# A change to a kernel

A Trainium2 kernel in raw Bass. Each change is traced through the code before it is run; then its result is given, and at the end why.

## The inputs

From the reference program:

~~~python
kernel_name = 'mk_metaformer_d1_conv_nhwc512_r4_15d77f'
_drawn_inputs = setup_inputs
def setup_inputs(seed: int=0):
    np.random.seed(seed)
    _w = jnp.asarray
    def _rec_inputs():
        import jax
        import jax.numpy as jnp
        _gk = jax.random.key(seed)
        x = -0.000125 + 0.9999 * jax.random.normal(jax.random.fold_in(_gk, 1), (16, 16, 16, 128), jnp.float32)
        return x
    x = _rec_inputs()
    def _L0_conv_setup():
        import jax, jax.numpy as jnp
        import numpy as np
        GROUPS = 8
        STRIDES = (1, 1)
        DILATION = (1, 1)
        key = jax.random.key(seed)
        k1, k2, k3 = jax.random.split(key, 3)
        inputs = jax.random.normal(k1, (16, 16, 16, 128), dtype=jnp.float32)
        kernel = jax.random.normal(k2, (3, 3, 128 // GROUPS, 128), dtype=jnp.float32) * 0.05
        bias = jax.random.normal(k3, (128,), dtype=jnp.float32) * 0.05
        return {'inputs': inputs, 'kernel': kernel, 'bias': bias}
    _L0_conv_all = _L0_conv_setup()
    _L0_conv_in = {k: v for k, v in _L0_conv_all.items() if k in ('kernel', 'bias')}
    del _L0_conv_all
    def _L0_ffn_setup():
        import jax, jax.numpy as jnp
        import numpy as np
        B, S, D, H, E, K = (2, 512, 128, 256, 8, 2)
        def _moe(x, router_w, w_gate, w_up, w_down):
            bsz, seq, d = x.shape
            flat = x.reshape(-1, d)
            logits = flat @ router_w.T
            topk_vals, topk_idx = jax.lax.top_k(logits, K)
            topk_w = jax.nn.softmax(topk_vals, axis=-1)
            s = flat.shape[0]
            dense_w = jnp.zeros((s, E), dtype=flat.dtype).at[jnp.arange(s)[:, None], topk_idx].add(topk_w)
            g = jnp.einsum('sd,edh->esh', flat, w_gate)
            u = jnp.einsum('sd,edh->esh', flat, w_up)
            y = jnp.einsum('esh,ehd->esd', jax.nn.silu(g) * u, w_down)
            out = jnp.einsum('esd,se->sd', y, dense_w)
            return out.reshape(bsz, seq, d)
        key = jax.random.key(seed)
        k1, k2, k3, k4, k5 = jax.random.split(key, 5)
        return {'x': jax.random.normal(k1, (B, S, D), dtype=jnp.float32), 'router_w': jax.random.normal(k2, (E, D), dtype=jnp.float32) * D ** (-0.5), 'w_gate': jax.random.normal(k3, (E, D, H), dtype=jnp.float32) * D ** (-0.5), 'w_up': jax.random.normal(k4, (E, D, H), dtype=jnp.float32) * D ** (-0.5), 'w_down': jax.random.normal(k5, (E, H, D), dtype=jnp.float32) * H ** (-0.5)}
    _L0_ffn_all = _L0_ffn_setup()
    _L0_ffn_in = {k: v for k, v in _L0_ffn_all.items() if k in ('router_w', 'w_gate', 'w_up', 'w_down')}
    del _L0_ffn_all
    return {'x': x, 'L0_conv_kernel': _L0_conv_in['kernel'], 'L0_conv_bias': _L0_conv_in['bias'], 'L0_ffn_router_w': _L0_ffn_in['router_w'], 'L0_ffn_w_gate': _L0_ffn_in['w_gate'], 'L0_ffn_w_up': _L0_ffn_in['w_up'], 'L0_ffn_w_down': _L0_ffn_in['w_down']}
def setup_inputs(seed=0):
    import zlib
    import numpy as np
    out = dict(_drawn_inputs(seed))
    spreads = {}
    factors = {}
    for name, (base, spread) in spreads.items():
        noise = np.random.default_rng([zlib.crc32(name.encode()), seed]).standard_normal(out[name].shape)
        drawn = base * np.exp(spread * noise) if base else spread * noise
        out[name] = jnp.asarray(drawn.astype(out[name].dtype))
    for name, factor in factors.items():
        out[name] = (out[name] * factor).astype(out[name].dtype)
    return out
~~~

## The kernel

This version passes the check below. Parts that the changes do not touch are left out, as marked.

~~~python
from contextlib import ExitStack
import numpy as np
import concourse.bass as bass
from concourse import mybir
ALU = mybir.AluOpType
ACT = mybir.ActivationFunctionType
AX = mybir.AxisListType
F32 = mybir.dt.float32
F32R = mybir.dt.float32r
F16 = mybir.dt.float16
U32 = mybir.dt.uint32
I32 = mybir.dt.int32
P = 128
IMG, HH, WW = 2, 16, 16
PAIRS = HH // 2
N = IMG * HH * WW
TT = N // P
CHUNKS = 8
TOK = CHUNKS * N
E = 8
H = 256
GROUPS = 8
GC = P // GROUPS
CH = 2
HC = P // CH
HG = GROUPS // CH
BANDS = 2 * 3
EPS_CONV, EPS_FFN = 1e-6, 1e-5
BATCHES = [(n, n + 1) for n in range(CHUNKS)]
LAST = len(BATCHES) - 1
BATCH_OF = [b for b, (c0, c1) in enumerate(BATCHES) for _ in range(c0, c1)]
PARTS = [(0, 4), (4, 7), (7, 8)]
PIECE = [4, 4, 2]
BT = max(c1 - c0 for c0, c1 in BATCHES) * TT
NT = [(c1 - c0) * TT for c0, c1 in PARTS]
GOFF = [c0 * N for c0, c1 in PARTS]
PIECES = [(g, i, i + PIECE[g]) for g in range(len(PARTS)) for i in range(0, NT[g], PIECE[g])]
FIRST_PIECE = [sum(p[0] < g for p in PIECES) for g in range(len(PARTS) + 1)]
YT0 = [0, 0, NT[1]]
CAP = TOK + P
FULL = -(-(2 * NT[0] * P - E * (P - 1)) // P) // 2 * 2
TILES = [FULL, 2 * CHUNKS * TT + E - 1 - FULL]
SLOTS = [(t + 1) // 2 for t in TILES]
FIRST = [sum(SLOTS[:r]) for r in range(len(TILES))]
UNITS = sum(SLOTS)
ROUND_OF_UNIT = [r for r, c in enumerate(SLOTS) for _ in range(c)]
COUNT = [min(2, TILES[r] - 2 * (u - FIRST[r])) for u, r in enumerate(ROUND_OF_UNIT)]
LAST_UNIT = [(2 * sum(NT[:g + 1]) + E - 2) // 2 for g in range(len(PARTS))]
SEGS = len(PARTS) * E
X_GROUPS = [(0, 1), (1, 2), (2, 4), (4, 6), (6, 8)]
POOL_GROUPS, POOL_BATCHES = 3, 1
EARLY = 4
DVE_PADS = 2
ROW = P + 3
ID, WEIGHT, RSTD = P, P + 1, P + 2
WROW = 2 * 2 * H + 2 * P
RING = 10
YB = 10
NOWHERE = 1 << 20
ADD_UNIT = 31
MAGIC = 1597463007.0
ROUNDER = 12582912.0
NEWTON_STEPS = 10
def metaformer_moe(nc, x_rows, x_cols, conv_k, conv_b, router, gate_up_w, down_w, out):
    zs = nc.dram_tensor("zs", [E * CAP + P, ROW], F32, kind="Internal").ap()
    yb = nc.dram_tensor("yb", [2 * TOK, P], F32, kind="Internal").ap()
    with ExitStack() as ctx:
        def sb(name, shape, dt=F32):
            return ctx.enter_context(nc.sbuf_tensor(name, shape, dt))
        def sem(name):
            return ctx.enter_context(nc.semaphore(name))
        ident = sb("ident", [P, P])
        centre = sb("centre", [P, P])
        ones, upper = sb("ones", [P, P], F16), sb("upper", [P, P], F16)
        expert_id = sb("expert_id", [P, E])
        ecap, estep = sb("ecap", [P, E]), sb("estep", [P, len(PARTS), E])
        tri = sb("tri", [P, SEGS, SEGS])
        tile_id, tile_row = sb("tile_id", [P, 1]), sb("tile_row", [P, 1])
        neghalf = sb("neghalf", [P, 4 * TT])
        half = sb("half", [P, 2])
        nulls = sb("nulls", [P, ROW])
        ck = sb("ck", [P, CH * BANDS * 2, GC])
        own8 = sb("own8", [P, GROUPS, GC])
        own = sb("own", [P, HG, GC])
        ckw = sb("ckw", [P, CH * BANDS, P])
        bias = sb("bias", [P, CH])
        rwT, rwc = sb("rwT", [P, E]), sb("rwc", [P, E])
        spare = sb("spare", [P, max(E * 2 * H, 2 * max(NT) * P)])
        ew = spare[:, 0:E * 2 * H].rearrange("p (e c) -> p e c", e=E)
        yt = spare[:, 0:2 * max(NT) * P].rearrange("p (k t c) -> p k t c", k=2, c=P)
        wall = sb("wall", [P, E * WROW], F32R)
        wall3 = wall[:].rearrange("p (e c) -> p e c", e=E)
        rows = sb("rows", [P, 2, CHUNKS * TT, ROW])
        xt = rows[:, 0, :, 0:P]
        xc = sb("xc", [P, CHUNKS, N])
        xn = [sb(f"xn{b}", [P, CH * IMG, P]) for b in range(2)]
        pad = [sb(f"pad{b}", [P, CH * IMG, PAIRS + 1, WW + 2]) for b in range(2)]
        relu = [sb(f"relu{b}", [P, N]) for b in range(2)]
        bn1, bn2 = sb("bn1", [P, TT, 6]), sb("bn2", [P, TT, 6])
        mv1, mv2 = sb("mv1", [P, CHUNKS * TT, 2]), sb("mv2", [P, CHUNKS * TT, 2])
        ve1, ve2 = sb("ve1", [P, CHUNKS * TT]), sb("ve2", [P, CHUNKS * TT])
        rstd1, rstd2 = sb("rstd1", [P, CHUNKS * TT]), sb("rstd2", [P, CHUNKS * TT])
        nmr1 = sb("nmr1", [P, CHUNKS * TT])
        guess = [sb(f"guess{b}", [P, 4 * TT]) for b in range(2)]
        square, scaled = sb("square", [P, 4 * TT]), sb("scaled", [P, 4 * TT])
        sorted_l = sb("sorted_l", [P, BT, E])
        sorted_e = sb("sorted_e", [P, BT, E], U32)
        oh = sb("oh", [P, 2, BT, E])
        mask = sb("mask", [P, BT + 1, E], F16)
        held_sum = sb("held_sum", [P, E])
        passed = sb("passed", [P, len(BATCHES), E], F16)
        gap, gap_n, th = sb("gap", [P, BT]), sb("gap_n", [P, BT]), sb("th", [P, BT])
        chosen = sb("chosen", [P, 2, BT, E])
        slot_f = sb("slot_f", [P, 2, BT])
        slot = sb("slot", [P, 2, CHUNKS * TT], U32)
        till = sb("till", [P, len(PARTS) + 1, E])
        count, tiles_a = sb("count", [P, len(PARTS), E]), sb("tiles_a", [P, len(PARTS), E])
        full_a, full, upto = sb("full_a", [P, E]), sb("full", [P, E]), sb("upto", [P, E])
        seg_tiles, seg_row = sb("seg_tiles", [P, SEGS]), sb("seg_row", [P, SEGS + 1])
        seg_gap, skip = sb("seg_gap", [P, SEGS]), sb("skip", [P, SEGS])
        tri_t, ends = sb("tri_t", [P, SEGS, SEGS]), sb("ends", [P, SEGS])
        passed_by = sb("passed_by", [P, 2, SEGS])
        entry_s, entry_row = sb("entry_s", [P, 2]), sb("entry_row", [P, 1])
        entry = sb("entry", [P, 2])
        tab = [sb(f"tab{r}", [1, 2 * t], I32) for r, t in enumerate(TILES)]
        base_i = sb("base_i", [1, E], I32)
        zt = sb("zt", [P, RING, 2, ROW])
        z_hi = [sb(f"z_hi{b}", [P, 2, P], F32R) for b in range(2)]
        z_lo = [sb(f"z_lo{b}", [P, 2, P], F32R) for b in range(2)]
        sg = [sb(f"sg{b}", [P, 2, H]) for b in range(2)]
        hh = [sb(f"hh{b}", [P, 2, H]) for b in range(2)]
        hT = [sb(f"hT{b}", [P, 2, H]) for b in range(2)]
        y = [sb(f"y{b}", [P, 2, P]) for b in range(YB)]
        def bank(name, cols=N):
            return ctx.enter_context(nc.psum_tensor(name, [P, cols], F32))
        ps_z, ps_y0 = bank("ps_z"), bank("ps_y0")
        ps_gu0, ps_gu1 = bank("ps_gu0", 2 * N), bank("ps_gu1", 2 * N)
        ps_h, ps_y1 = bank("ps_h"), bank("ps_y1")
        ps_x = [ps_z[:], ps_y0[:]]
        ps_conv = [ps_gu0[:, 0:N], ps_gu0[:, N:2 * N]]
        ps_t, ps_w = ps_gu1[:, 0:N], [ps_gu1[:, 0:N]] + [ps_gu1[:, N:2 * N]] * (E - 1)
        ps_gu = [ps_gu0[:], ps_gu1[:]]
        ps_y = [ps_y0[:], ps_y1[:]]
        def ps_route(b):
            return (ps_h[:], ps_y1[:])[(b - LAST - 1) % 2]
        def logits_of(b):
            cols = (BATCHES[b][1] - BATCHES[b][0]) * TT * E
            return ps_route(b)[:, 0:cols].rearrange("p (t e) -> p t e", e=E)
        def ranks_of(b):
            cols = (BATCHES[b][1] - BATCHES[b][0]) * TT * E + E
            return ps_route(b)[:, BT * E:BT * E + cols].rearrange("p (t e) -> p t e", e=E)
        def ends_of(b):
            return ranks_of(b)[:, (BATCHES[b][1] - BATCHES[b][0]) * TT, :]
        def table_of(r):
            return ps_route((PARTS[0][1] - 1, LAST)[r])[:, 2 * P:N]
        x_loaded = [sem(f"x_loaded{n}") for n in range(CHUNKS)]
        xc_loaded = [sem(f"xc_loaded{n}") for n in range(CHUNKS)]
        ck_loaded, bias_loaded, rw_loaded = sem("ck_loaded"), sem("bias_loaded"), sem("rw_loaded")
        ew_loaded = [sem(f"ew_loaded{e}") for e in range(E)]
        down_loaded = sem("down_loaded")
        ident_zeroed, ident_ready, centre_ready = sem("ident_zeroed"), sem("ident_ready"), sem("centre_ready")
        pads_zeroed, neghalf_ready, nulls_ready = sem("pads_zeroed"), sem("neghalf_ready"), sem("nulls_ready")
        iod_ready, upper_ready, ids_ready = sem("iod_ready"), sem("upper_ready"), sem("ids_ready")
        own_ready, ckw_ready = sem("own_ready"), sem("ckw_ready")
        rstd1_warm = sem("rstd1_warm")
        rwT_ready, rwc_ready = sem("rwT_ready"), sem("rwc_ready")
        w_ready_ps, w_hi_ready, w_lo_ready = sem("w_ready_ps"), sem("w_hi_ready"), sem("w_lo_ready")
        bn1_ready, mv1_ready, ve1_ready, rstd1_made, rstd1_ready = (
            sem("bn1_ready"), sem("mv1_ready"), sem("ve1_ready"), sem("rstd1_made"), sem("rstd1_ready"))
        xn_ready, xnT_ready = sem("xn_ready"), sem("xnT_ready")
        pad_even, pad_odd = sem("pad_even"), sem("pad_odd")
        conv_ready, relu_ready, t_ready = sem("conv_ready"), sem("relu_ready"), sem("t_ready")
        t_rows_ready, t_copied, logits_ready = sem("t_rows_ready"), sem("t_copied"), sem("logits_ready")
        bn2_ready, mv2_ready, ve2_ready, rstd2_made, newton_step = (
            sem("bn2_ready"), sem("mv2_ready"), sem("ve2_ready"), sem("rstd2_made"), sem("newton_step"))
        sorted_ready, chosen_ready, oh_ready, mask_ready, rank_ready, slot_step, slots_ready = (
            sem("sorted_ready"), sem("chosen_ready"), sem("oh_ready"), sem("mask_ready"), sem("rank_ready"),
            sem("slot_step"), sem("slots_ready"))
        held_summed, passed_ready = sem("held_summed"), sem("passed_ready")
        gap_made, gap_ready, th_ready, w_ready = sem("gap_made"), sem("gap_ready"), sem("th_ready"), sem("w_ready")
        scattered = [sem(f"scattered{n}") for n in range(CHUNKS)]
        counted, tiles_step = sem("counted"), sem("tiles_step")
        table_step, entry_ready, table_ps_ready, table_ready, regions_ready = (
            sem("table_step"), sem("entry_ready"), sem("table_ps_ready"), sem("table_ready"), sem("regions_ready"))
        nulls_stored = sem("nulls_stored")
        zt_loaded = [sem(f"zt_loaded{r}") for r in range(RING)]
        zT_ready, z_hi_ready, z_lo_ready = sem("zT_ready"), sem("z_hi_ready"), sem("z_lo_ready")
        gu_ready, sg_ready, h_ready, hps_ready, hT_ready = (
            sem("gu_ready"), sem("sg_ready"), sem("h_ready"), sem("hps_ready"), sem("hT_ready"))
        yps_ready, y_ready = sem("yps_ready"), sem("y_ready")
        y_stored = [sem(f"y_stored{b}") for b in range(YB)]
        yt_loaded = [sem(f"yt_loaded{i}") for i in range(len(PIECES))]
        first_added, rows_ready, out_stored = sem("first_added"), sem("rows_ready"), sem("out_stored")
        def tiles_of(chunks):
            return slice(chunks[0] * TT, chunks[1] * TT)
        parities = [(slice(0, HC), 0), (slice(HC, P), 1)]
        banded = "p (q j w) -> p q j w"
        block = ctx.enter_context(nc.Block())
        def stored_by(u):
            return sum(16 * COUNT[v] for v in range(u % YB, u + 1, YB))
        def loaded_by(u):
            return sum(16 * COUNT[v] for v in range(u % RING, u + 1, RING))
        def gather_row(queue, piece, k):
            g, i0, i1 = PIECES[piece]
            lo = k * TOK + GOFF[g]
            results = yb[lo:lo + P * NT[g], :].rearrange("(p t) c -> p t c", p=P)
            queue.dma_start(yt[:, k, YT0[g] + i0:YT0[g] + i1, :], results[:, i0:i1, :]).then_inc(yt_loaded[piece], 16)
        @block.sync
        def _(sp):
            def load_x(n):
                sp.dma_start(xt[:, n * TT:(n + 1) * TT, :], x_rows[n]).then_inc(x_loaded[n], 16)
            def load_xc(n):
                sp.dma_start(xc[:, n, :], x_cols[n]).then_inc(xc_loaded[n], 16)
            def load_gate_up(e):
                sp.dma_start(ew[:, e], gate_up_w[:, e]).then_inc(ew_loaded[e], 16)
            load_x(0)
            load_gate_up(0)
            load_gate_up(1)
            load_x(1)
            load_gate_up(2)
            load_x(2)
# ... lines 222 to 231 left out
            sp.dma_start(wall3[:, :, 4 * H:5 * H].bitcast(F32), down_w).then_inc(down_loaded, 16)
            sp.wait_ge(nulls_ready, 2)
            sp.dma_start(zs[E * CAP:E * CAP + P, :], nulls[:]).then_inc(nulls_stored, 16)
            def pad_regions():
                sp.wait_ge(regions_ready, 1)
                _, ends_at = nc.values_load_multi_w_load_instructions(
                    base_i[0:1, :], engines=[mybir.EngineType.SP], min_val=0, max_val=E * CAP,
                    skip_runtime_bounds_check_because="a region's count is at most the number of tokens")
                for e in range(E):
                    sp.dma_start(zs[bass.ds(ends_at[e], P), :], nulls[:]).then_inc(nulls_stored, 16)
            def chunks_landed(chunks):
                for n in range(*chunks):
                    sp.wait_ge(scattered[n], 16 * 2 * TT)
            def load_units(first, last):
# ... lines 246 to 248 left out
                _, starts = nc.values_load_multi_w_load_instructions(
                    tab[r][0:1, TILES[r] + i:TILES[r] + i + held], engines=[mybir.EngineType.SP],
                    min_val=0, max_val=E * CAP,
                    skip_runtime_bounds_check_because="the table's rows are clamped to the null tile on the chip")
                for u in range(first, last):
                    if u >= RING:
                        sp.wait_ge(y_stored[(u - RING) % YB], stored_by(u - RING))
                    for s in range(COUNT[u]):
                        sp.dma_start(zt[:, u % RING, s, :], zs[bass.ds(starts[2 * (u - first) + s], P), :]
                                     ).then_inc(zt_loaded[u % RING], 16)
            def load_round(lo, hi):
                for first in range(lo, hi, 4):
                    load_units(first, min(first + 4, hi))
            def results_landed(g):
                for u in range(LAST_UNIT[g] - YB + 1, LAST_UNIT[g] + 1):
                    sp.wait_ge(y_stored[u % YB], stored_by(u))
            def gather_rows(g):
                results_landed(g)
                if g == 1:
                    sp.wait_ge(rows_ready, FIRST_PIECE[1])
                for piece in range(FIRST_PIECE[g], FIRST_PIECE[g + 1]):
                    for k in range(2):
                        gather_row(sp, piece, k)
            def store_rows(g):
                stored = out[GOFF[g]:GOFF[g] + P * NT[g], :].rearrange("(p t) c -> p t c", p=P)
                for piece in range(FIRST_PIECE[g], FIRST_PIECE[g + 1]):
                    _, i0, i1 = PIECES[piece]
                    lo = PARTS[g][0] * TT
                    sp.wait_ge(rows_ready, piece + 1)
                    sp.dma_start(stored[:, i0:i1, :], xt[:, lo + i0:lo + i1, :]).then_inc(out_stored, 16)
# ... lines 279 to 295 left out
        def _(pe):
            def keep_warm(times):
                for _ in range(times):
                    nc.tensor.matmul(ps_y1[:, 0:P], ident[:], ident[:], start=True, stop=True)
            def transpose_x(n):
                pe.wait_ge(xn_ready, n + 1)
                if n >= 2:
                    pe.wait_ge(pad_even, n - 1)
                    pe.wait_ge(pad_odd, n - 1)
                for q in range(TT):
                    last = nc.tensor.transpose(ps_x[n % 2][:, q * P:(q + 1) * P], xn[n % 2][:, q, :], ident[:])
                last.then_inc(xnT_ready, 1)
# ... lines 308 to 321 left out
            def transpose_t(n):
                pe.wait_ge(t_ready, n + 1)
                if n >= 1:
                    pe.wait_ge(t_copied, 2 * n)
                else:
                    pe.wait_ge(w_lo_ready, 1)
                for t in range(TT):
                    last = nc.tensor.transpose(ps_t[:, t * P:(t + 1) * P], xc[:, n, t * P:(t + 1) * P], ident[:])
                last.then_inc(t_rows_ready, 1)
            def logits(n):
                b = BATCH_OF[n]
                if n == BATCHES[b][0] and b >= 2:
                    pe.wait_ge(slots_ready, b - 1)
                    if b - 2 == PARTS[0][1] - 1:
                        pe.wait_ge(table_ready, 1)
                pe.wait_ge(t_ready, n + 1)
                for t in range(TT):
                    last = nc.tensor.matmul(logits_of(b)[:, (n - BATCHES[b][0]) * TT + t, :],
                                            xc[:, n, t * P:(t + 1) * P], rwc[:], start=True, stop=True)
                last.then_inc(logits_ready, 1)
            def centre_weights(e):
                pe.wait_ge(ew_loaded[e], 16)
                if e >= 2:
                    pe.wait_ge(w_lo_ready, e)
                nc.tensor.matmul(ps_w[e], centre[:], ew[:, e], start=True, stop=True).then_inc(w_ready_ps, 1)
            def rank(b):
# ... lines 348 to 350 left out
                dst = ranks_of(b)
                nc.tensor.matmul(dst, upper[:], mask[:, BT - held:BT + 1, :], start=True, stop=False)
                nc.tensor.matmul(dst, ones[:], passed[:, b:b + 1, :].broadcast_to([P, held + 1, E]),
                                 start=False, stop=False)
                for t in range(held):
                    last = nc.tensor.matmul(dst[:, t + 1:held + 1, :], ones[:],
                                            mask[:, BT - held + t:BT - held + t + 1, :].broadcast_to([P, held - t, E]),
                                            start=False, stop=t == held - 1)
                last.then_inc(rank_ready, 1)
            def table(r):
                pe.wait_ge(entry_ready, r + 1)
                for c in range(2):
                    last = nc.tensor.matmul(table_of(r)[0:1, c * TILES[r]:(c + 1) * TILES[r]],
                                            entry[0:TILES[r], c:c + 1], ident[0:TILES[r], 0:TILES[r]],
                                            start=True, stop=True)
                last.then_inc(table_ps_ready, 1)
            def experts_of(first, last):
                r = ROUND_OF_UNIT[first]
                i = 2 * (first - FIRST[r])
                held = sum(COUNT[first:last])
                pe.wait_ge(table_ready, r + 1)
                _, at = nc.values_load_multi_w_load_instructions(
                    tab[r][0:1, i:i + held], engines=[mybir.EngineType.PE], min_val=0, max_val=(E - 1) * WROW,
                    skip_runtime_bounds_check_because="the table's experts are clamped to the last one on the chip")
                return {u: at[2 * (u - first):2 * (u - first) + COUNT[u]] for u in range(first, last)}
            def transpose_z(u):
                pe.wait_ge(zt_loaded[u % RING], loaded_by(u))
                if u >= 1:
                    pe.wait_ge(z_hi_ready, u)
                    pe.wait_ge(z_lo_ready, u)
                for s in range(COUNT[u]):
                    last = nc.tensor.transpose(ps_z[:, s * P:(s + 1) * P], zt[:, u % RING, s, 0:P], ident[:])
                last.then_inc(zT_ready, 1)
            def gate_up(u, at):
# ... lines 385 to 388 left out
                for s in range(COUNT[u]):
                    hi, lo = wall[:, bass.ds(at[s], 2 * H)], wall[:, bass.ds(at[s] + 2 * H, 2 * H)]
                    dst = ps_gu[u % 2][:, s * N:(s + 1) * N]
                    nc.tensor.matmul(dst, z_lo[u % 2][:, s, :], hi, start=True, stop=False)
                    nc.tensor.matmul(dst, z_hi[u % 2][:, s, :], hi, start=False, stop=False)
                    last = nc.tensor.matmul(dst, z_hi[u % 2][:, s, :], lo, start=False, stop=True)
                last.then_inc(gu_ready, 1)
            def transpose_h(u):
# ... lines 397 to 481 left out
        def _(act):
# ... lines 483 to 494 left out
            def pads(n):
                act.wait_ge(xnT_ready, n + 1)
                if n >= 2:
                    act.wait_ge(conv_ready, CH * (n - 1))
                for rows_of, par in parities[:1 if n < DVE_PADS else 2]:
                    nc.scalar.copy(pad[n % 2][rows_of, :, par:par + PAIRS, 1:1 + WW],
                                   ps_x[n % 2][rows_of, :].rearrange(banded, q=CH * IMG, j=PAIRS)
                                   ).then_inc((pad_even, pad_odd)[par], 1)
            def conv_relu(n, h):
                act.wait_ge(conv_ready, CH * n + h + 1)
                if h == 0 and n >= 2:
                    act.wait_ge(t_ready, n - 1)
                for rows_of, par in parities:
                    last = nc.scalar.activation(
                        relu[n % 2][h * HC:(h + 1) * HC, :].rearrange("p (b k m) -> p b k m", b=IMG, k=2)[:, :, par, :],
                        ps_conv[h][rows_of, 0:N // CH].rearrange("p (b m) -> p b m", b=IMG),
                        ACT.Relu, bias=bias[rows_of, h:h + 1])
                last.then_inc(relu_ready, 1)
            def copy_rows(n):
                act.wait_ge(t_rows_ready, n + 1)
                for k in range(2):
                    nc.scalar.copy(rows[:, k, n * TT:(n + 1) * TT, 0:P], ps_t.rearrange("p (t c) -> p t c", t=TT)
                                   ).then_inc(t_copied, 1)
            def row_scalars(b):
                i, c = tiles_of(BATCHES[b]), (BATCHES[b][1] - BATCHES[b][0]) * TT
                act.wait_ge(gap_ready, b + 1)
                nc.scalar.copy(rows[:, :, i, RSTD], rstd2[:, i].rearrange("p (o t) -> p o t", o=1)
                               .broadcast_to([P, 2, c]))
                if b >= 1:
                    act.wait_ge(w_ready, b)
                nc.scalar.activation(th[:], gap_n[:], ACT.Tanh, scale=0.5).then_inc(th_ready, 1)
                act.wait_ge(th_ready, b + 1)
                nc.scalar.activation(rows[:, 0, i, WEIGHT], th[:, 0:c], ACT.Identity, bias=half[:, 0:1],
                                     scale=half[:, 0:1])
                nc.scalar.activation(rows[:, 1, i, WEIGHT], th[:, 0:c], ACT.Identity, bias=half[:, 0:1],
                                     scale=half[:, 1:2]).then_inc(w_ready, 1)
            def weight_heads(e):
                act.wait_ge(w_ready_ps, e + 1)
                nc.scalar.copy(wall3[:, e, 0:2 * H], ps_w[e]).then_inc(w_hi_ready, 1)
            def z_heads(u):
                c = COUNT[u] * P
                act.wait_ge(zT_ready, u + 1)
                if u >= 2:
                    act.wait_ge(gu_ready, u - 1)
                nc.scalar.copy(z_hi[u % 2][:].rearrange("p s c -> p (s c)")[:, 0:c], ps_z[:, 0:c]
                               ).then_inc(z_hi_ready, 1)
            def silu(u):
                act.wait_ge(gu_ready, u + 1)
                if u >= 2:
                    act.wait_ge(h_ready, u - 1)
                for s in range(COUNT[u]):
                    last = nc.scalar.activation(sg[u % 2][:, s, :], ps_gu[u % 2][:, s * N:s * N + H], ACT.Silu,
                                                scale=zt[:, u % RING, s, RSTD:RSTD + 1])
                last.then_inc(sg_ready, 1)
            def y_rows(u):
                act.wait_ge(yps_ready, u + 1)
                if u >= YB:
                    act.wait_ge(y_stored[u % YB], stored_by(u - YB))
                for s in range(COUNT[u]):
                    last = nc.scalar.activation(y[u % YB][:, s, :], ps_y[u % 2][:, s * P:(s + 1) * P], ACT.Identity,
                                                scale=zt[:, u % RING, s, WEIGHT:WEIGHT + 1])
                last.then_inc(y_ready, 1)
# ... lines 557 to 593 left out
            for u in range(UNITS + 2):
# ... lines 595 to 600 left out
                if u >= 2:
                    y_rows(u - 2)
            for u in range(UNITS - YB, UNITS):
                act.wait_ge(y_stored[u % YB], stored_by(u))
            for piece in range(FIRST_PIECE[2], FIRST_PIECE[3]):
                for k in range(2):
                    gather_row(act, piece, k)
        @block.vector
        def _(dve):
            def stats_x(n):
                dve.wait_ge(x_loaded[n], 16)
                if n >= 1:
                    dve.wait_ge(mv1_ready, n)
                for t in range(TT):
                    nc.vector.bn_stats(bn1[:, t, :], xt[:, n * TT + t, :]).then_inc(bn1_ready, 1)
                dve.wait_ge(bn1_ready, (n + 1) * TT)
                for t in range(TT):
                    last = nc.vector.bn_aggr(mv1[:, n * TT + t, :], bn1[:, t, :])
                last.then_inc(mv1_ready, 1)
            def variance_x(group):
                i = tiles_of(X_GROUPS[group])
                dve.wait_ge(mv1_ready, X_GROUPS[group][1])
                nc.vector.tensor_scalar(ve1[:, i], mv1[:, i, 1], 1.0, EPS_CONV, ALU.mult, ALU.add
                                        ).then_inc(ve1_ready, 1)
            newtons = [0]
            def inverse_root(v, dst):
# ... lines 627 to 629 left out
                r, r_next = guess[0][:, 0:c], guess[1][:, 0:c]
                nc.vector.tensor_scalar(r.bitcast(I32), v.bitcast(I32), -0.5, MAGIC, ALU.mult, ALU.add
                                        ).then_inc(newton_step, 1)
                for k in range(3):
# ... lines 634 to 644 left out
            def shift_x(group):
                i = tiles_of(X_GROUPS[group])
                if group < POOL_GROUPS:
                    dve.wait_ge(rstd1_made, group + 1)
                else:
                    dve.wait_ge(ve1_ready, group + 1)
                    inverse_root(ve1[:, i], rstd1[:, i])
                nc.vector.scalar_tensor_tensor(nmr1[:, i], mv1[:, i, 0], -1.0, rstd1[:, i], ALU.mult, ALU.mult
                                               ).then_inc(rstd1_ready, 1)
            def pad_odds(n):
                rows_of, par = parities[1]
                dve.wait_ge(xnT_ready, n + 1)
                nc.vector.tensor_copy(pad[n % 2][rows_of, :, par:par + PAIRS, 1:1 + WW],
                                      ps_x[n % 2][rows_of, :].rearrange(banded, q=CH * IMG, j=PAIRS)
                                      ).then_inc(pad_odd, 1)
            def residual(n):
                dve.wait_ge(relu_ready, CH * (n + 1))
                dve.wait_ge(xc_loaded[n], 16)
                nc.vector.tensor_tensor(xc[:, n, :], relu[n % 2][:], xc[:, n, :], ALU.add).then_inc(t_ready, 1)
            def stats_t(n):
                dve.wait_ge(t_copied, 2 * n + 1)
                if n >= 1:
                    dve.wait_ge(mv2_ready, n)
                for t in range(TT):
                    nc.vector.bn_stats(bn2[:, t, :], xt[:, n * TT + t, :]).then_inc(bn2_ready, 1)
                dve.wait_ge(bn2_ready, (n + 1) * TT)
                for t in range(TT):
                    last = nc.vector.bn_aggr(mv2[:, n * TT + t, :], bn2[:, t, :])
                last.then_inc(mv2_ready, 1)
            def deviation_t(b):
                i = tiles_of(BATCHES[b])
                dve.wait_ge(mv2_ready, BATCHES[b][1])
                nc.vector.tensor_scalar(ve2[:, i], mv2[:, i, 1], 1.0, EPS_FFN, ALU.mult, ALU.add
                                        ).then_inc(ve2_ready, 1)
                if b >= POOL_BATCHES:
                    dve.wait_ge(ve2_ready, b + 1)
                    inverse_root(ve2[:, i], rstd2[:, i])
# ... lines 682 to 709 left out
            def scale_gap(b):
                c = (BATCHES[b][1] - BATCHES[b][0]) * TT
                dve.wait_ge(gap_made, b + 1)
                if b < POOL_BATCHES:
                    dve.wait_ge(rstd2_made, b + 1)
                if b >= 1:
                    dve.wait_ge(th_ready, b)
                nc.vector.tensor_tensor(gap_n[:, 0:c], gap[:, 0:c], rstd2[:, tiles_of(BATCHES[b])], ALU.mult
                                        ).then_inc(gap_ready, 1)
            def slots(b):
                i, c = tiles_of(BATCHES[b]), (BATCHES[b][1] - BATCHES[b][0]) * TT
                dve.wait_ge(rank_ready, b + 1)
                nc.vector.tensor_tensor(chosen[:, :, 0:c], oh[:, :, 0:c],
                                        ranks_of(b)[:, 0:c, :].rearrange("p (o t) e -> p o t e", o=1)
                                        .broadcast_to([P, 2, c, E]), ALU.mult).then_inc(slot_step, 1)
                dve.wait_ge(slot_step, 2 * b + 1)
                nc.vector.tensor_reduce(slot_f[:, :, 0:c], chosen[:, :, 0:c], AX.X, ALU.add).then_inc(slot_step, 1)
                dve.wait_ge(slot_step, 2 * b + 2)
                nc.vector.tensor_copy(slot[:, :, i], slot_f[:, :, 0:c]).then_inc(slots_ready, 1)
            def pass_on(b):
                c = (BATCHES[b][1] - BATCHES[b][0]) * TT
                if b >= 1:
                    dve.wait_ge(passed_ready, b + 1)
                nc.vector.tensor_reduce(held_sum[:], mask[:, BT - c:BT, :].rearrange("p t e -> p e t"), AX.X, ALU.add
                                        ).then_inc(held_summed, 1)
                dve.wait_ge(held_summed, b + 1)
                nc.vector.tensor_tensor(passed[:, b + 1, :], passed[:, b, :], held_sum[:], ALU.add
                                        ).then_inc(passed_ready, 1)
# ... lines 738 to 749 left out
            def first_table():
# ... lines 751 to 757 left out
                nc.vector.tensor_tensor(tri_t[:, 0:E, 0:E], tri[:, 0:E, 0:E],
                                        full[:].rearrange("p (o e) -> p o e", o=1).broadcast_to([P, E, E]), ALU.mult
                                        ).then_inc(table_step, 1)
                nc.vector.tensor_scalar(skip[:, 0:E], full[:], -float(P), float(CAP), ALU.mult, ALU.add
                                        ).then_inc(table_step, 1)
                dve.wait_ge(table_step, 4)
                nc.vector.tensor_reduce(ends[:, 0:E], tri_t[:, 0:E, 0:E], AX.X, ALU.add).then_inc(table_step, 1)
                dve.wait_ge(table_step, 5)
                nc.vector.tensor_scalar(upto[:], ends[:, 0:E], float(FULL), None, ALU.min).then_inc(table_step, 1)
                nc.vector.tensor_scalar(passed_by[:, 0, 0:E], ends[:, 0:E], tile_id[:], float(WROW),
                                        ALU.is_le, ALU.mult)
# ... lines 769 to 775 left out
                dve.wait_ge(table_step, 8)
                nc.vector.tensor_scalar(entry[:, 0:1], entry_s[:, 0:1], float((E - 1) * WROW), None, ALU.min)
                nc.vector.tensor_scalar(entry[:, 1:2], entry_s[:, 1:2], tile_row[:], float(E * CAP),
                                        ALU.add, ALU.min).then_inc(entry_ready, 1)
            def second_table():
# ... lines 781 to 789 left out
                dve.wait_ge(table_step, 10)
                nc.vector.tensor_tensor(tri_t[:], tri[:],
                                        seg_tiles[:].rearrange("p (o s) -> p o s", o=1).broadcast_to([P, SEGS, SEGS]),
                                        ALU.mult).then_inc(table_step, 1)
                dve.wait_ge(table_step, 11)
                nc.vector.tensor_tensor(seg_gap[:], seg_row[:, 1:], seg_row[:, 0:SEGS], ALU.subtract
                                        ).then_inc(table_step, 1)
                dve.wait_ge(table_step, 13)
                nc.vector.tensor_reduce(ends[:], tri_t[:], AX.X, ALU.add).then_inc(table_step, 1)
                nc.vector.scalar_tensor_tensor(skip[:], seg_tiles[:], -float(P), seg_gap[:], ALU.mult, ALU.add
                                               ).then_inc(table_step, 1)
                dve.wait_ge(table_step, 15)
                nc.vector.scalar_tensor_tensor(passed_by[:, 0], ends[:], tile_id[:],
                                               estep[:].rearrange("p g e -> p (g e)"), ALU.is_le, ALU.mult)
                nc.vector.scalar_tensor_tensor(passed_by[:, 1], ends[:], tile_id[:], skip[:], ALU.is_le, ALU.mult
                                               ).then_inc(table_step, 1)
                dve.wait_ge(table_step, 16)
                nc.vector.tensor_reduce(entry_s[:], passed_by[:], AX.X, ALU.add).then_inc(table_step, 1)
                dve.wait_ge(table_step, 17)
                nc.vector.tensor_scalar(entry_row[:], entry_s[:, 1:2], tile_row[:], seg_row[:, 0:1], ALU.add, ALU.add
                                        ).then_inc(table_step, 1)
                dve.wait_ge(table_ps_ready, 1)
                nc.vector.tensor_scalar(entry[:, 0:1], entry_s[:, 0:1], float((E - 1) * WROW), None, ALU.min)
                dve.wait_ge(table_step, 18)
                nc.vector.tensor_scalar(entry[:, 1:2], entry_row[:], float(E * CAP), None, ALU.min
                                        ).then_inc(entry_ready, 1)
            def table_row(g):
                dve.wait_ge(table_ps_ready, g + 1)
                nc.vector.tensor_copy(tab[g][:], table_of(g)[0:1, 0:2 * TILES[g]]).then_inc(table_ready, 1)
            def weight_tails(e):
                dve.wait_ge(w_hi_ready, e + 1)
                nc.vector.tensor_tensor(wall3[:, e, 2 * H:4 * H], ps_w[e], wall3[:, e, 0:2 * H].bitcast(F32),
                                        ALU.subtract).then_inc(w_lo_ready, 1)
            def z_tails(u):
                c = COUNT[u] * P
                dve.wait_ge(z_hi_ready, u + 1)
                if u >= 2:
                    dve.wait_ge(gu_ready, u - 1)
                nc.vector.tensor_tensor(z_lo[u % 2][:].rearrange("p s c -> p (s c)")[:, 0:c], ps_z[:, 0:c],
                                        z_hi[u % 2][:].rearrange("p s c -> p (s c)")[:, 0:c].bitcast(F32), ALU.subtract
                                        ).then_inc(z_lo_ready, 1)
            def gated(u):
                dve.wait_ge(sg_ready, u + 1)
                if u >= 2:
                    dve.wait_ge(hps_ready, u - 1)
                for s in range(COUNT[u]):
                    last = nc.vector.scalar_tensor_tensor(
                        hh[u % 2][:, s, :], ps_gu[u % 2][:, s * N + H:(s + 1) * N], zt[:, u % RING, s, RSTD:RSTD + 1],
                        sg[u % 2][:, s, :], ALU.mult, ALU.mult)
                last.then_inc(h_ready, 1)
            def h_cols(u):
                c = COUNT[u]
                dve.wait_ge(hps_ready, u + 1)
                if u >= 2:
                    dve.wait_ge(yps_ready, u - 1)
                nc.vector.tensor_copy(hT[u % 2][:, 0:c, :].rearrange("p s c -> p (s c)"), ps_h[:, 0:c * H]
                                      ).then_inc(hT_ready, 1)
            def add_rows(piece):
                g, i0, i1 = PIECES[piece]
                lo = PARTS[g][0] * TT
                sums = xt[:, lo + i0:lo + i1, :]
                dve.wait_ge(yt_loaded[piece], 32)
                nc.vector.tensor_tensor(sums, sums, yt[:, 0, YT0[g] + i0:YT0[g] + i1, :], ALU.add
                                        ).then_inc(first_added, 1)
                dve.wait_ge(first_added, piece + 1)
                nc.vector.tensor_tensor(sums, sums, yt[:, 1, YT0[g] + i0:YT0[g] + i1, :], ALU.add
                                        ).then_inc(rows_ready, 1)
            stats_x(0)
            variance_x(0)
            shift_x(0)
            dve.wait_ge(ck_loaded, 16)
            dve.wait_ge(own_ready, 4)
            nc.vector.tensor_tensor(
                ckw[:].rearrange("p k (a g o) -> p (k a) g o", a=2, g=HG),
                ck[:].rearrange("p k (g o) -> p k g o", g=1).broadcast_to([P, CH * BANDS * 2, HG, GC]),
                own[:].rearrange("p (k g) o -> p k g o", k=1).broadcast_to([P, CH * BANDS * 2, HG, GC]),
                ALU.mult).then_inc(ckw_ready, 1)
            dve.wait_ge(pads_zeroed, 2)
            pad_odds(0)
            stats_x(1)
            variance_x(1)
            weight_tails(0)
            dve.wait_ge(rwT_ready, 1)
            nc.vector.tensor_copy(rwc[:], ps_h[:, 0:E]).then_inc(rwc_ready, 1)
            shift_x(1)
            stats_x(2)
            weight_tails(1)
            stats_x(3)
            variance_x(2)
            pad_odds(1)
            dve.wait_ge(iod_ready, 11)
            residual(0)
            shift_x(2)
            weight_tails(2)
            top_two(0)
            stats_t(0)
            deviation_t(0)
            slots(0)
            scale_gap(0)
            pass_on(0)
            weight_tails(3)
            stats_x(4)
            stats_x(5)
            variance_x(3)
            shift_x(3)
            for n in range(1, CHUNKS):
                residual(n)
                if n >= 2:
                    if n == PARTS[1][1]:
                        count_tiles(1)
                    slots(n - 1)
                    pass_on(n - 1)
                if EARLY + n - 1 < E:
                    weight_tails(EARLY + n - 1)
                if n in (1, 2):
                    stats_x(n + 5)
                if n == 3:
                    variance_x(4)
                    shift_x(4)
                if n == PARTS[0][1]:
                    count_tiles(0)
                    first_table()
                if n == PARTS[0][1] + 1:
                    table_row(0)
                if n == CHUNKS - 1:
                    z_tails(0)
                top_two(n)
                if n < CHUNKS - 1:
                    stats_t(n)
                    deviation_t(n)
                    scale_gap(n)
            for u in range(UNITS + 2):
                if u == 3:
                    table_row(1)
                if u + 1 < UNITS:
                    z_tails(u + 1)
                if u < UNITS:
                    gated(u)
                if u == 0:
                    stats_t(CHUNKS - 1)
                    deviation_t(LAST)
                    scale_gap(LAST)
                if u == 1:
                    slots(LAST)
                if u == 2:
                    count_tiles(2)
                    second_table()
                if 1 <= u <= UNITS:
                    h_cols(u - 1)
                if 0 <= u - ADD_UNIT < FIRST_PIECE[1]:
                    add_rows(u - ADD_UNIT)
            for piece in range(FIRST_PIECE[1], len(PIECES)):
                add_rows(piece)
        @block.gpsimd
        def _(pool):
            last_row = nc.gpsimd.to_reg(E * CAP - 1)
            last_token = nc.gpsimd.to_reg(2 * TOK - 1)
            def rstd_x(group):
                i = tiles_of(X_GROUPS[group])
                pool.wait_ge(ve1_ready, group + 1)
                nc.gpsimd.tensor_tensor(rstd1[:, i], ve1[:, i], neghalf[:, 0:i.stop - i.start], ALU.pow
                                        ).then_inc(rstd1_made, 1)
            def rstd_t(b):
                i = tiles_of(BATCHES[b])
                pool.wait_ge(ve2_ready, b + 1)
                nc.gpsimd.tensor_tensor(rstd2[:, i], ve2[:, i], neghalf[:, 0:i.stop - i.start], ALU.pow
                                        ).then_inc(rstd2_made, 1)
            def dispatch(n):
                b = BATCH_OF[n]
                pool.wait_ge(slots_ready, b + 1)
                pool.wait_ge(w_ready, b + 1)
                pool.wait_ge(t_copied, 2 * (n + 1))
                for i in range(2 * TT):
                    t, k = divmod(i, 2)
                    nc.gpsimd.indirect_dma_start(
                        zs, bass.IndirectOffsetOnAxis(slot[:, k, n * TT + t:n * TT + t + 1], 0),
                        rows[:, k, n * TT + t, :], None, bounds_check=last_row, oob_is_err=False
                    ).then_inc(scattered[n], 16)
            def combine_rows(u):
                pool.wait_ge(y_ready, u + 1)
                for s in range(COUNT[u]):
                    nc.gpsimd.indirect_dma_start(
                        yb, bass.IndirectOffsetOnAxis(zt[:, u % RING, s, ID:ID + 1].bitcast(U32), 0),
                        y[u % YB][:, s, :], None, bounds_check=last_token, oob_is_err=False
                    ).then_inc(y_stored[u % YB], 16)
            nc.gpsimd.memset(ident[:], 0.0).then_inc(ident_zeroed, 1)
            nc.gpsimd.memset(neghalf[:], -0.5).then_inc(neghalf_ready, 1)
            nc.gpsimd.memset(half[:, 0:1], 0.5).then_inc(neghalf_ready, 1)
            nc.gpsimd.memset(half[:, 1:2], -0.5).then_inc(neghalf_ready, 1)
            pool.wait_ge(ident_zeroed, 1)
            nc.gpsimd.affine_select(out=ident[:], in_=ident[:], compare_op=ALU.not_equal, fill=1.0, base=0,
                                    pattern=[[-1, P]], channel_multiplier=1).then_inc(ident_ready, 1)
            nc.gpsimd.memset(centre[:], -1.0 / P).then_inc(centre_ready, 1)
            pool.wait_ge(neghalf_ready, 3)
            nc.gpsimd.tensor_tensor(rstd1[:, 0:1], half[:, 0:1], neghalf[:, 0:1], ALU.pow).then_inc(rstd1_warm, 1)
            pool.wait_ge(centre_ready, 1)
            nc.gpsimd.affine_select(out=centre[:], in_=centre[:], compare_op=ALU.not_equal, fill=1.0 - 1.0 / P, base=0,
                                    pattern=[[-1, P]], channel_multiplier=1).then_inc(centre_ready, 1)
            nc.gpsimd.memset(own8[:], 1.0).then_inc(own_ready, 1)
            pool.wait_ge(own_ready, 1)
            nc.gpsimd.affine_select(out=own8[:], in_=own8[:], compare_op=ALU.is_ge, fill=0.0, base=0,
                                    pattern=[[-GC, GROUPS], [0, GC]], channel_multiplier=1).then_inc(own_ready, 1)
            pool.wait_ge(own_ready, 2)
            nc.gpsimd.affine_select(out=own8[:], in_=own8[:], compare_op=ALU.is_ge, fill=0.0, base=GC - 1,
                                    pattern=[[GC, GROUPS], [0, GC]], channel_multiplier=-1).then_inc(own_ready, 1)
            pool.wait_ge(own_ready, 3)
            nc.gpsimd.tensor_tensor(own[:], own8[:, 0:HG], own8[:, HG:GROUPS], ALU.add).then_inc(own_ready, 1)
            for b in range(2):
                nc.gpsimd.memset(pad[b][:], 0.0).then_inc(pads_zeroed, 1)
            pool.wait_ge(rstd1_warm, 1)
            rstd_x(0)
            nc.gpsimd.memset(ones[:], 1.0).then_inc(upper_ready, 1)
            nc.gpsimd.memset(upper[:], 1.0).then_inc(upper_ready, 1)
            nc.gpsimd.memset(tri[:], 1.0).then_inc(upper_ready, 1)
            pool.wait_ge(upper_ready, 3)
            nc.gpsimd.affine_select(out=upper[:], in_=upper[:], compare_op=ALU.is_gt, fill=0.0, base=0,
                                    pattern=[[1, P]], channel_multiplier=-1).then_inc(upper_ready, 1)
            rstd_x(1)
            nc.gpsimd.affine_select(out=tri[:], in_=tri[:], compare_op=ALU.is_ge, fill=0.0, base=0,
                                    pattern=[[1, SEGS], [-1, SEGS]], channel_multiplier=0).then_inc(iod_ready, 1)
            nc.gpsimd.iota(expert_id[:], pattern=[[1, E]], base=0, channel_multiplier=0,
                           allow_small_or_imprecise_dtypes=True).then_inc(iod_ready, 1)
            nc.gpsimd.iota(ecap[:], pattern=[[CAP, E]], base=0, channel_multiplier=0,
                           allow_small_or_imprecise_dtypes=True).then_inc(iod_ready, 1)
            nc.gpsimd.iota(passed[:, 0, :], pattern=[[CAP // P, E]], base=0, channel_multiplier=0,
                           allow_small_or_imprecise_dtypes=True).then_inc(passed_ready, 1)
            for g in range(len(PARTS)):
                for k in range(2):
                    nc.gpsimd.iota(rows[:, k, tiles_of(PARTS[g]), ID].bitcast(I32), pattern=[[1, NT[g]]],
                                   base=GOFF[g] + k * TOK, channel_multiplier=NT[g]).then_inc(ids_ready, 1)
            nc.gpsimd.memset(seg_row[:, SEGS:], float(2 * E * CAP)).then_inc(iod_ready, 1)
            nc.gpsimd.memset(estep[:, :, 0:E - 1], float(WROW)).then_inc(iod_ready, 1)
            nc.gpsimd.memset(estep[:, 0:len(PARTS) - 1, E - 1], -float((E - 1) * WROW)).then_inc(iod_ready, 1)
            nc.gpsimd.memset(estep[:, len(PARTS) - 1, E - 1:E], 0.0).then_inc(iod_ready, 1)
            nc.gpsimd.iota(tile_id[:], pattern=[[0, 1]], base=0, channel_multiplier=1,
                           allow_small_or_imprecise_dtypes=True).then_inc(iod_ready, 1)
            nc.gpsimd.iota(tile_row[:], pattern=[[0, 1]], base=0, channel_multiplier=P,
                           allow_small_or_imprecise_dtypes=True).then_inc(iod_ready, 1)
            nc.gpsimd.memset(mask[:, BT, :], 0.0).then_inc(iod_ready, 1)
            nc.gpsimd.memset(gap_n[:], 0.0).then_inc(iod_ready, 1)
            nc.gpsimd.memset(nulls[:], 0.0).then_inc(nulls_ready, 1)
            pool.wait_ge(nulls_ready, 1)
            nc.gpsimd.memset(nulls[:, ID:ID + 1].bitcast(U32), NOWHERE).then_inc(nulls_ready, 1)
            rstd_x(2)
            rstd_t(0)
            pool.wait_ge(ids_ready, 2 * len(PARTS))
            for n in range(CHUNKS):
                dispatch(n)
            for u in range(UNITS):
                combine_rows(u)
def kernel(x, L0_conv_kernel, L0_conv_bias, L0_ffn_router_w, L0_ffn_w_gate, L0_ffn_w_up, L0_ffn_w_down):
    import concourse.bacc as bacc
    from concourse.bass_utils import run_bass_kernel_spmd
    gate, up, down = (np.asarray(w) for w in (L0_ffn_w_gate, L0_ffn_w_up, L0_ffn_w_down))
    x = np.asarray(x)
    tokens = x.reshape(CHUNKS, IMG, PAIRS, 2, WW, P).transpose(0, 1, 3, 2, 4, 5).reshape(CHUNKS, TT, P, P)
    taps = np.pad(np.asarray(L0_conv_kernel).reshape(3, 3, GC, CH, HG, GC), [(1, 1)] + [(0, 0)] * 5)
    bands = np.stack([np.stack([np.stack([taps[2 * below + 2 - odd_in - odd_out] for odd_out in range(2)])
                                for below in range(2)]) for odd_in in range(2)])
    arrays = {
        "x_rows": tokens.transpose(0, 2, 1, 3),
        "x_cols": tokens.reshape(CHUNKS, N, P).transpose(0, 2, 1),
        "conv_k": bands.transpose(0, 6, 4, 5, 1, 3, 2, 7).reshape(P, CH * BANDS * 2, GC),
        "conv_b": np.tile(np.asarray(L0_conv_bias).reshape(CH, HC).T, (2, 1)),
        "router": np.asarray(L0_ffn_router_w).T,
        "gate_up_w": np.concatenate([gate.transpose(1, 0, 2), up.transpose(1, 0, 2)], axis=2),
        "down_w": down.reshape(E, 2, P, P).transpose(2, 0, 1, 3).reshape(P, E, 2 * P),
    }
    arrays = {k: np.ascontiguousarray(a) for k, a in arrays.items()}
    nc = bacc.Bacc("TRN2", target_bir_lowering=False, num_devices=1)
    args = [nc.dram_tensor(k, a.shape, mybir.dt.from_np(a.dtype), kind="ExternalInput").ap()
            for k, a in arrays.items()]
    out = nc.dram_tensor("out", [TOK, P], F32, kind="ExternalOutput").ap()
    metaformer_moe(nc, *args, out)
    rows = run_bass_kernel_spmd(nc, [arrays], core_ids=[0]).results[0]["out"]
    tiles = np.concatenate([rows[off:off + P * nt].reshape(P, nt, P) for off, nt in zip(GOFF, NT)], axis=1)
    return tiles.transpose(1, 0, 2).reshape(CHUNKS, IMG, 2, PAIRS, WW, P).transpose(0, 1, 3, 2, 4, 5).reshape(x.shape)
~~~

## The check

Each version is built for the chip and then run in the instruction-level simulator with its race detector on. The run must end, and the outputs must be finite and agree with the reference within bounds. A version can fail by a data race, a semaphore race, a deadlock, NaN or inf, wrong values, a read of memory that it has not written, or a refusal by the build. The simulator fills memory that was never written with NaN and refuses most reads of bytes that still belong to an earlier tile.

## Change 1, to the kernel above

~~~diff
--- before.py
+++ after.py
@@ -56,14 +56,13 @@
 WROW = 2 * 2 * H + 2 * P
 RING = 10
 YB = 10
-NOWHERE = 1 << 20
 ADD_UNIT = 31
 MAGIC = 1597463007.0
 ROUNDER = 12582912.0
 NEWTON_STEPS = 10
 def metaformer_moe(nc, x_rows, x_cols, conv_k, conv_b, router, gate_up_w, down_w, out):
     zs = nc.dram_tensor("zs", [E * CAP + P, ROW], F32, kind="Internal").ap()
-    yb = nc.dram_tensor("yb", [2 * TOK, P], F32, kind="Internal").ap()
+    yb = nc.dram_tensor("yb", [2 * TOK + P, P], F32, kind="Internal").ap()
     with ExitStack() as ctx:
         def sb(name, shape, dt=F32):
             return ctx.enter_context(nc.sbuf_tensor(name, shape, dt))
@@ -942,8 +941,6 @@
                 add_rows(piece)
         @block.gpsimd
         def _(pool):
-            last_row = nc.gpsimd.to_reg(E * CAP - 1)
-            last_token = nc.gpsimd.to_reg(2 * TOK - 1)
             def rstd_x(group):
                 i = tiles_of(X_GROUPS[group])
                 pool.wait_ge(ve1_ready, group + 1)
@@ -963,14 +960,14 @@
                     t, k = divmod(i, 2)
                     nc.gpsimd.indirect_dma_start(
                         zs, bass.IndirectOffsetOnAxis(slot[:, k, n * TT + t:n * TT + t + 1], 0),
-                        rows[:, k, n * TT + t, :], None, bounds_check=last_row, oob_is_err=False
+                        rows[:, k, n * TT + t, :], None
                     ).then_inc(scattered[n], 16)
             def combine_rows(u):
                 pool.wait_ge(y_ready, u + 1)
                 for s in range(COUNT[u]):
                     nc.gpsimd.indirect_dma_start(
                         yb, bass.IndirectOffsetOnAxis(zt[:, u % RING, s, ID:ID + 1].bitcast(U32), 0),
-                        y[u % YB][:, s, :], None, bounds_check=last_token, oob_is_err=False
+                        y[u % YB][:, s, :], None
                     ).then_inc(y_stored[u % YB], 16)
             nc.gpsimd.memset(ident[:], 0.0).then_inc(ident_zeroed, 1)
             nc.gpsimd.memset(neghalf[:], -0.5).then_inc(neghalf_ready, 1)
@@ -1029,7 +1026,8 @@
             nc.gpsimd.memset(gap_n[:], 0.0).then_inc(iod_ready, 1)
             nc.gpsimd.memset(nulls[:], 0.0).then_inc(nulls_ready, 1)
             pool.wait_ge(nulls_ready, 1)
-            nc.gpsimd.memset(nulls[:, ID:ID + 1].bitcast(U32), NOWHERE).then_inc(nulls_ready, 1)
+            nc.gpsimd.iota(nulls[:, ID:ID + 1].bitcast(I32), pattern=[[0, 1]], base=2 * TOK, channel_multiplier=1
+                           ).then_inc(nulls_ready, 1)
             rstd_x(2)
             rstd_t(0)
             pool.wait_ge(ids_ready, 2 * len(PARTS))
~~~

### Trace

1. The hunks in order.
 - `NOWHERE` is deleted, and `yb` grows from `2 * TOK` = 8192 to `2 * TOK + P` = 8320 DRAM rows.
 - `last_row` and `last_token` are deleted.
 - `dispatch` scatters rows to `zs` with no `bounds_check` argument.
 - `combine_rows` scatters `y` to `yb` with no `bounds_check` argument.
 - The ID column of `nulls` becomes an iota, 8192 + p on partition p, with the same `nulls_ready` increment.

2. Names. `NOWHERE` was read only by the replaced memset, and the two registers only by the two scatters. No printed use is left over.

3. The new iota writes `nulls[:, ID:ID + 1].bitcast(I32)`, one 4-byte element per partition in SBUF. The `rows[..., ID]` iotas have the same engine and dtype. `pool.wait_ge(nulls_ready, 1)` orders it after the zero fill. `sp.wait_ge(nulls_ready, 2)` still sees 1 + 1 before nulls go to `zs`. Each partition writes only its own word, so no cross-core read arises.

4. Can a `zs` scatter run out of range without its check? `CAP` = 4096 + 128 = 4224, and `passed` starts at 33e on each of 128 partitions, which the ones matmul sums to 4224e. An expert receives at most 4096 rows, so expert 7 ends at or below 7 * 4224 + 4095 = 33663. That is below `E * CAP` = 33792. Real slots are in range by the printed arithmetic.

5. Can a `yb` index run out of range? Real IDs come from `base=GOFF[g] + k * TOK` and `channel_multiplier=NT[g]`, at most 8191. Null IDs run from 8192 to 8319, inside 8320 rows. `gather_row` reads only rows below 8192, so the dump rows never reach `out`. Null rows carry zero z and zero weight, so finite zeros land there.

6. Does one DMA repeat a destination? `zs[ends, P)` receives nulls 0..127 in order. A tile with r real rows then holds nulls 0 to 127 - r, each once. A tile clamped to `E * CAP` holds all 128, each once. No repeat occurs inside a DMA.

7. Do two DMAs repeat a destination? `FULL`: 4096 - 1016 = 3080, over 128 rounds up to 25, made even 24. `TILES` = [24, 64 + 7 - 24 = 47], 71 tiles, hence 9088 tile rows for 8192 real ones. At least 896 null rows must be stored. Only 128 dump rows exist, so on every input several DMAs name the same dump rows. Formerly 1 << 20 exceeded `last_token`, so those writes were dropped.

8. Are those repeats ordered? `SLOTS` = [12, 24], so `UNITS` = 36. In `combine_rows` the only wait is `pool.wait_ge(y_ready, u + 1)`. The slots of one unit go out back to back with no wait: at u = 0 both tiles are full and disjoint. At u = 12 the same form applies. At u = 35 `COUNT` is 1. Across units, `y_rows` waits for `y_stored` of u - 10 only, so units 26 to 35 have no completion wait between them. Round 0 holds full tiles only. The experts' remainders belong to the final part, whose tiles come last in the table, with any null tiles behind them, so overlapping null writes gather there. The lines of `count_tiles` are left out, but the pigeonhole count does not depend on them.

9. Does the shared Pool queue order them? The Trainium skill's DMA page says that two DMAs through one engine are not ordered in their writes, and that nothing orders DMAs across the 16 engines; the completion semaphore is the ordering. No such wait stands between two scatters. Both write zero, so values cannot differ, yet the accesses are unordered writes to the same DRAM rows.

10. Could the checker miss it? Passing code gathers part 0 of `yb` while later units still scatter elsewhere in it, so whole-tensor footprints are not what is compared. Either actual rows are followed, which exposes the overlap, or indirect targets are not followed. The Trainium skill does not say which.

11. Weighing: indices, initialisation, semaphore counts and values hold. The remaining fault is write against write on `yb` rows 8192 and up, present on every input. The forecast is a data race, with doubt over whether indirect destinations on one queue are compared.

Verdict before the run: it fails with a data race (chance of passing: 36 in 100).

### Result

The version failed with a data race.

~~~text
RaceCondition: Single-core race (core 0)
WRITE(yb) without proper synchronization with prior op WRITE(yb) that updates y_stored7 to 80, but this WRITE only waited on y_stored7 >= 64. Both are SDMA packets (numbered per (queue, engine) ring, over the whole run, in the order their producers registered them): prior is packet #118 on SWDGE queue 0 (qPoolDynamic) engine 15; current is packet #126 on SWDGE queue 0 (qPoolDynamic) engine 3: different SDMA engines of one queue, and nothing but a waited semaphore orders packets across engines. Remedy: wait the earlier DMA's semaphore before issuing the later one, or keep every packet of one de [cut]
Prior Instruction I-6032 :  PL DMACopy out=[dt.float32@yb_set:[[128, 8320], [1, 128]]] in=[dt.float32@y7_set:[[256, 128], [1, 128]], dt.uint32@zt_set+1962:[[2620, 128], [1, 1]], R[Pool_last_index_6030]] queue=qPoolDynamic mode=Copy oob_is_err=True cce_op=AluOpType.bypass single_packet=False ant_dge_precooked=False  update:S[y_stored7]+=16
Current Instruction I-6060 :  PL DMACopy out=[dt.float32@yb_set:[[128, 8320], [1, 128]]] in=[dt.float32@y1_set:[[256, 128], [1, 128]], dt.uint32@zt_set+390:[[2620, 128], [1, 1]], R[Pool_last_index_6058]] queue=qPoolDynamic mode=Copy oob_is_err=True cce_op=AluOpType.bypass single_packet=False ant_dge_precooked=False  update:S[y_stored1]+=16
~~~

## Trying a fix

Steps 7 to 9 found it: y_stored7 at 80 is unit 27's first slot, and zt_set+390 with y1 is unit 31's first slot. Both name shared dump rows on engines 15 and 3. Completion waits between scatters are needed; the message's remedy is cut.

~~~diff
--- before.py
+++ after.py
@@ -965,5 +965,9 @@
             def combine_rows(u):
                 pool.wait_ge(y_ready, u + 1)
+                if u > FIRST[1]:
+                    pool.wait_ge(y_stored[(u - 1) % YB], stored_by(u - 1))
                 for s in range(COUNT[u]):
+                    if u >= FIRST[1] and s >= 1:
+                        pool.wait_ge(y_stored[u % YB], stored_by(u) - 16 * (COUNT[u] - s))
                     nc.gpsimd.indirect_dma_start(
                         yb, bass.IndirectOffsetOnAxis(zt[:, u % RING, s, ID:ID + 1].bitcast(U32), 0),
~~~

From unit 12 every scatter waits for the one before it; round 0 holds full tiles only. For unit 31, `stored_by(30)` follows the waits that covered unit 27. The counts include only increments already issued by Pool, and later ones follow the wait, so no deadlock or semaphore race should arise. The dump rows stay and no `bounds_check` argument returns. The remaining risk is a null row in round 0 or a second hidden fault. Chance of passing: 90 in 100.

The patched version passed the check.

The run confirms that waiting out earlier scatters removes the race, with no `bounds_check` argument and the dump rows kept; the patched version was not run on a chip. It cures with more order than needed: pairs without a shared dump row wait too, so overlap among round 1's scatters is given up. "From unit 12 every scatter waits" is false of unit 12's first. "the message's remedy is cut" is false of its first alternative, a wait on the earlier DMA's semaphore, which is printed and is what the patch does. Such waits are one way out; scatters that name no common row need none. "round 0 holds full tiles only" rests partly on left-out `count_tiles`.

## Why change 1 failed

The deciding rule is in the message and on the Trainium skill's DMA page: sharing one queue does not order packets on different SDMA engines; waiting for the earlier DMA's completion semaphore does. Before the change, `last_token` dropped every null row's write, because 1 << 20 lies far above 8191, so two scatters to `yb` had no row in common.

On a chip the order would also be open, but null rows write zeros and `gather_row` reads only rows below 8192. By the code, only the checker objects (not run).

The trace in hindsight. Steps 7 to 9 decided it, but step 9's "No such wait stands between two scatters" is worded too widely: `y_rows(u)` waits for unit u - 10, as step 8 says, and `combine_rows(u)` waits for `y_rows(u)`. Parts of step 8 rested on left-out lines, round 0's full tiles among them. That the remainders belong to the final part needs `count_tiles`, and the printed lines speak against it: `gather_rows(1)` waits only for units up to `LAST_UNIT[1]` = 31, so tiles 0 to 63 must hold every row of the first two parts, and an expert's last, partly filled tile may stand before the final part's tiles. The reported unit 27 starts at tile 54, while the rows of those two parts alone fill 56 tiles. Its "no completion wait between them" left unprinted waits open, and the first run bears it out for the reported pair. The result answers step 10's doubt: the checker follows actual rows and SDMA engines, although the printed operand spans all 8320 rows. Step 4 is supported as well, since the patched version still scatters to `zs` without `last_row` and passes.

To carry over. When a bounds check that discards padding rows of an indirect scatter is replaced by a dump area, count the padding rows against the dump rows, and check whether a completion wait stands between any two scatters that name the same dump row.
